# A change to a kernel

A Trainium2 kernel in Tile. Each change is traced through the code before it is run; then its result is given, and at the end why.

## The inputs

The reference program's inputs, by name, type and shape:

~~~text
x: float32 [8, 2048, 64]
adj: int32 [2048, 2048]
L0_gnn_W: float32 [64, 64]
L0_gnn_a: float32 [128, 1]
L0_gnn_node_weights: float32 [2048]
L0_gnn_node_bias: float32 [2048]
L0_gnn_ln_gamma: float32 [64]
L0_gnn_ln_beta: float32 [64]
L1_gnn_w0: float32 [1, 1]
L1_gnn_b0: float32 [1]
L1_gnn_wa: float32 [64]
L1_gnn_ba: float32 [64]
L2_gnn_W_self: float32 [64, 64]
L2_gnn_b_self: float32 [64]
L2_gnn_W_neigh: float32 [64, 64]
L2_gnn_b_neigh: float32 [64]
L2_gnn_ln_gamma: float32 [64]
L2_gnn_ln_beta: float32 [64]
L3_gnn_Wh: float32 [4, 64, 64]
L3_gnn_bh: float32 [4, 64]
L3_gnn_Wo: float32 [64, 256]
L3_gnn_bo: float32 [64]
L3_gnn_gamma: float32 [64]
L3_gnn_beta: float32 [64]
~~~

## The kernel

This version passes the check below. Parts that the changes do not touch are left out, as marked.

~~~python
from contextlib import ExitStack
import concourse.bass as bass
import concourse.tile as tile
from concourse import mybir
from concourse.masks import make_identity
from concourse._compat import with_exitstack
F32 = mybir.dt.float32
BF16 = mybir.dt.bfloat16
F16 = mybir.dt.float16
FP8 = mybir.dt.float8e4
I32 = mybir.dt.int32
U32 = mybir.dt.uint32
AF = mybir.ActivationFunctionType
ALU = mybir.AluOpType
AX = mybir.AxisListType
PSUM = bass.MemoryType.PSUM
P = 128
EPS = 1e-5
NEG = -(2.0**100)
LIFT = 60.0
LEVEL = 15.0
S_MAX = 60.0
RSQRT = float(0x5F3759DF)
@with_exitstack
def kernel_body(ctx: ExitStack, tc: tile.TileContext, ins: dict, out: bass.AP):
    nc = tc.nc
    x, adj = ins["x"], ins["adj"]
    B, N, D = x.shape
    NT = N // P
    BD = B * D
    NP = B // 2
    CW = 512
    NCH = N // CW
    TPC = CW // P
    HN = ins["L3_gnn_Wh"].shape[0]
    GN = 64
    GB = 32
    NG = P // GN
    GS = 5
    GE = GS * P
    SL = 24
    WINDOWS = [(0, 20), (10, 32), (20, 44), (32, 54), (44, 64)]
    def blocks_of(s):
        a, b = WINDOWS[s]
        return [(k, max(a, k * GB), min(b, (k + 1) * GB)) for k in range(GN // GB) if a < (k + 1) * GB and b > k * GB]
    FIRST_OF = [min(s for s in range(GS) if any(x[0] == k for x in blocks_of(s))) for k in range(GN // GB)]
    LAST_OF = [max(s for s in range(GS) if any(x[0] == k for x in blocks_of(s))) for k in range(GN // GB)]
    TOGETHER = ((0, 3), (1, 4), (2,))
    QS = [(s, x[0]) for s in range(GS) for x in blocks_of(s)]
    NQ = len(QS)
    MID = GS // 2
    FROM = [QS.index((s, WINDOWS[s][0] // GB)) * GB + WINDOWS[s][0] % GB for s in range(GS)]
    def node_block(g, k):
        return slice(g * GN + k * GB, g * GN + (k + 1) * GB)
    const = ctx.enter_context(tc.tile_pool(name="const", bufs=1))
    ident = const.tile([P, P], F32, name="ident")
# ... lines 57 to 67 left out
    def over(v, shape):
        for _ in shape[1:-1]:
            v = v.unsqueeze(1)
        return v.to_broadcast(shape)
# ... lines 72 to 80 left out
        pt = psp.tile([P, NP, P], F32, name="pt")
# ... lines 82 to 124 left out
    X = main.tile([P, NT, B, D], F32, name="X")
    deg = main.tile([P, NT], F32, name="deg")
    own_edge = main.tile([P, NT], F32, name="own_edge")
    listed = main.tile([P, NT], F32, name="listed")
    offs = main.tile([P, NT], F32, name="offs")
    ends = main.tile([P, NT], F32, name="ends")
    room = main.tile([P, 2], F32, name="room")
    SelT = main.tile([P, NT, GE], FP8, name="SelT")
    Sel = main.tile([P, NT, NG, NQ, GB], FP8, name="Sel")
    src = main.tile([P, NT, GS, NG], U32, name="src")
    bounds = main.tile([P, 3], F32, name="bounds")
    group = main.tile([P, NG], F16, name="group")
# ... lines 137 to 162 left out
        at = ap_.tile([P, N], I32, name="at", bufs=3)
# ... lines 164 to 210 left out
        held = []
# ... lines 212 to 248 left out
    before = aw.tile([P, P], F32, name="before")
    nc.gpsimd.iota(before, pattern=[[1, P]], base=0, channel_multiplier=-1, allow_small_or_imprecise_dtypes=True)
# ... lines 251 to 272 left out
    for it in range(NT):
        at = ats.pop(it) if it in ats else load(it)
        nc.scalar.dma_start(X[:, it], x[:, it * P:(it + 1) * P, :].rearrange("b p d -> p b d"))
        key = ap_.tile([P, N], F16, name="key")
        nc.vector.scalar_tensor_tensor(key, at, 0, from_end, op0=ALU.is_gt, op1=ALU.mult)
        on = ap_.tile([P, N], BF16, name="on")
        nc.scalar.activation(on, key, AF.Sign, accum_out=deg[:, it:it + 1])
        for c in range(NCH if it < DENSE else 0):
            pt = aps.tile([P, TPC, P], F32, name="pt")
# ... lines 282 to 332 left out
        nc.vector.tensor_scalar(at_, at_, float(N), None, op0=ALU.min)
# ... lines 334 to 337 left out
    wk = l0.enter_context(tc.tile_pool(name="l0k", bufs=2))
    ps_e = l0.enter_context(tc.tile_pool(name="l0pse", bufs=2, space=PSUM))
    ps_o = l0.enter_context(tc.tile_pool(name="l0pso", bufs=3, space=PSUM))
    ps_w = l0.enter_context(tc.tile_pool(name="l0psw", bufs=1, space=PSUM))
    held, zs, stats = {}, {}, {}
    def fetch(it):
        hs = wk.tile([P, GS * NG, B, D], F32, name="hs")
# ... lines 345 to 357 left out
        held[it] = hs, self_, pe
    def weights(it):
        hs, self_, pe = held[it]
# ... lines 361 to 366 left out
        held[it] = hs, self_, w, wm
    def weigh(it):
        hs, self_, w, wm = held[it]
        po = ps_o.tile([P, BD], F32, name="po")
        pd = ps_w.tile([P, B], F32, name="pd")
# ... lines 372 to 384 left out
        held[it] = po, pd
    def divide(it):
        po, pd = held.pop(it)
        rd = wk.tile([P, B], F32, name="rd")
        nc.vector.reciprocal(rd, pd)
        z = zs[it] = po.rearrange("p (b d) -> p b d", d=D)
        for b in range(B):
            nc.scalar.activation(z[:, b], z[:, b], AF.Copy, scale=rd[:, b:b + 1])
# ... lines 393 to 400 left out
        zs[it] = z, e
# ... lines 402 to 409 left out
        own = slice(it % 2 * B, it % 2 * B + B)
# ... lines 411 to 434 left out
    with ExitStack() as l1:
        wp = l1.enter_context(tc.tile_pool(name="l1w", bufs=1))
        wk = l1.enter_context(tc.tile_pool(name="l1k", bufs=2))
        pa = l1.enter_context(tc.tile_pool(name="l1pa", bufs=8, space=PSUM))
        HB = B // 2
# ... lines 440 to 452 left out
        R = wp.tile([P, NT, 3, 2, 2, HB * D], BF16, name="R")
# ... lines 454 to 472 left out
                rest = pw.tile([P, 2 * BD], F32, name="rest")
# ... lines 474 to 487 left out
                rec = wk.tile([P, HB * D], F32, name="rec")
# ... lines 489 to 497 left out
        with tc.tile_pool(name="l1r", bufs=2) as pw:
# ... lines 499 to 505 left out
        for it in range(FIRST):
            finish(it, sums[it])
        gk = l1.enter_context(tc.tile_pool(name="l1g", bufs=8))
# ... lines 509 to 537 left out
        for k, (it, jt) in enumerate(steps):
# ... lines 539 to 551 left out
    f3w = fast.enter_context(tc.tile_pool(name="f3w", bufs=1))
    recs = f3w.tile([P, NT, B], F32, name="recs")
    last_recs = f3w.tile([P, HN, B], F32, name="last_recs")
    RD = 2 * HN * NP
    recT = f3w.tile([RD, P], F32, name="recT")
    few = f3w.tile([RD, NT], F32, name="few")
# ... lines 558 to 560 left out
    def misc(shape):
        return ps_m.tile(shape, F32, name="pm")
# ... lines 563 to 566 left out
    mean_row = f3w.tile([P, P], F32, name="mean_row")
    nc.vector.memset(mean_row, 1.0 / (B * P))
    shift = f3w.tile([P, 1], F32, name="shift")
    keep = f3w.tile([P, 2], F32, name="keep")
# ... lines 571 to 575 left out
    def turn_nodes(it):
# ... lines 577 to 585 left out
    def load_weights(h):
# ... lines 587 to 590 left out
        for k in range(2):
            half = slice(k * D, (k + 1) * D)
# ... lines 593 to 595 left out
    def prepare(h):
        wb, ob = blocks[h]
        for k in range(2):
            half = slice(k * D, (k + 1) * D)
# ... lines 600 to 615 left out
    def set_shifts():
        pm = misc([P, HN])
        nc.tensor.matmul(pm, mean_row, self_sc, start=True, stop=True)
# ... lines 619 to 623 left out
    with ExitStack() as l2:
        wp = l2.enter_context(tc.tile_pool(name="l2w", bufs=1))
        wk = l2.enter_context(tc.tile_pool(name="l2k", bufs=2))
# ... lines 627 to 640 left out
        nc.vector.tensor_scalar(r_deg, deg, 1.0, None, op0=ALU.max)
# ... lines 642 to 647 left out
        with ExitStack() as turned:
            tk = turned.enter_context(tc.tile_pool(name="l2t", bufs=2))
            ps = turned.enter_context(tc.tile_pool(name="l2ps", bufs=2, space=PSUM))
            pa = turned.enter_context(tc.tile_pool(name="l2py", bufs=2, space=PSUM))
            for t in turns:
                xT = tk.tile([P, NP, P], F32, name="xT")
                transposed(xT, X[:, t], ps)
                py = pa.tile([P, NP, 2, P], F32, name="py")
# ... lines 656 to 665 left out
                rest = tk.tile([P, NP, P], F32, name="rest", bufs=3)
# ... lines 667 to 670 left out
        gk = l2.enter_context(tc.tile_pool(name="l2g", bufs=8))
        pa = l2.enter_context(tc.tile_pool(name="l2pa", bufs=4, space=PSUM))
# ... lines 673 to 685 left out
        def scaled(to, v, stats, k, b):
            rstd, nmr = stats
            own = slice(k * B + b, k * B + b + 1)
            nc.scalar.activation(to[:, b], v[:, b], AF.Identity, scale=rstd[:, own], bias=nmr[:, own])
        def both(v, stats, k, b, on_dve):
            rstd, nmr = stats
            for i, b_ in enumerate((b, b + 1, b + B // 2, b + B // 2 + 1)):
                own = slice(k * B + b_, k * B + b_ + 1)
# ... lines 694 to 751 left out
        def finish(it):
# ... lines 753 to 755 left out
            if not together:
                together.append((small.tile([P, 4, NP, 6], F32, name="l2_st")[:, 0:sizes[0]], []))
# ... lines 758 to 790 left out
        beside = {**{2 + 4 * h: (prepare, h) for h in range(HN)}, 64: (turn_nodes, 0),
# ... lines 792 to 820 left out
    ptab = dram.tile([N, 3 * BD], BF16, name="ptab")
    ktab = dram.tile([N + 1, BE], F32, name="ktab")
    no_row(ktab)
    utab = dram.tile([NT, P, BD], F32, name="utab")
    dtab = dram.tile([NT, RD, P], F32, name="dtab")
    itab = dram.tile([NT, RD, P], F32, name="itab")
    bo = rows("bo", ins["L3_gnn_bo"], f3w)
# ... lines 828 to 834 stand in the diff
        ps_m = heads.enter_context(tc.tile_pool(name="f3psm", bufs=1, space=PSUM))
        hbs = [wk.tile([P, NP, 2 * E], F32, name=f"hb{k}", bufs=1) for k in range(2)]
        for hb in hbs:
            for end in (0, 2 * E - 1):
                nc.gpsimd.memset(hb[:, :, end:end + 1], 1.0)
        Us, os, xss, xsTs, ws, pos, h2s, zs, dTs, Rs, hTs = ({} for _ in range(11))
        def quarters(W, v, hs):
            pq = ps_s.tile([P, 2, 2, 2, P], F32, name="pscore")
            for n, h in enumerate(hs):
                for k in range(2):
                    own = slice(k * D, (k + 1) * D)
                    for j in range(2):
                        to = own if j == 0 else slice((1 - k) * D, (2 - k) * D)
                        nc.tensor.matmul(pq[to, j, n].rearrange("p a n -> p (a n)"), W[own, h, own],
                                         v(h)[own, 2 * j:2 * j + 2].rearrange("p a n -> p (a n)"), start=True, stop=True)
            return pq
        def sides(it, h0):
            pu = quarters(G, lambda h: xTs[it].rearrange("p (a n) -> p a n", n=P), (h0, h0 + 1))
            if h0 == 0:
                Us[it] = wk.tile([P, NP, HN, P], F32, name="U")
            U = Us[it].rearrange("p (j a) h n -> p j a h n", j=2)
            nc.scalar.copy(U[:, :, :, h0], pu[:, :, 0])
            nc.vector.tensor_copy(U[:, :, :, h0 + 1], pu[:, :, 1])
        TURN = (0, 2, 1, 4, 3)
        steps = [(it, g, s) for it in range(NT) for g in range(NG) for s in TURN]
        OPEN, CLOSE = (0, 2), (1, 3)
        def fetch(k):
            it, g, s = steps[k]
            xss[k] = gk.tile([P, BD], F32, name="xs")
            gather(xss[k], xtab, it, s, g)
        def turn(k):
            pt = ps_t.tile([P, NP, P], F32, name="pt")
            for p in range(NP):
                nc.tensor.transpose(pt[:, p], xss[k][:, p * P:(p + 1) * P], ident)
            xsTs[k] = wk.tile([P, NP, P], F32, name="xsT", bufs=3)
            nc.scalar.copy(xsTs[k], pt)
        def score(k):
            it, g, s = steps[k]
            i0, ni = g * GN + WINDOWS[s][0], WINDOWS[s][1] - WINDOWS[s][0]
            pscore = ps_s.tile([P, 2, CW], F32, name="pscore")
            xsT = xsTs.pop(k)
            for p in range(NP):
                for k_ in range(2):
                    half = slice(k_ * D, (k_ + 1) * D)
                    f0 = p * HN * ni
                    nc.tensor.matmul(pscore[:, k_, f0:f0 + HN * ni].rearrange("p (h i) -> p h i", i=ni),
                                     xsT[half, p], Us[it][half, p, :, i0:i0 + ni], start=True, stop=True)
            w = ws[k] = wk.tile([P, 2, NP, HN, ni], F32, name="w", bufs=4)
            nc.scalar.activation(w.rearrange("p k a h i -> p k (a h i)"), pscore[:, :, 0:NP * HN * ni], AF.Exp)
            edge = Sel[:, it, g].rearrange("p q n -> p (q n)")[:, FROM[s]:FROM[s] + ni].unsqueeze(1).to_broadcast([P, NP * 2 * HN, ni])
            wt = w.rearrange("p k a h i -> p (k a h) i")
            nc.vector.scalar_tensor_tensor(wt, wt, 3.0e38, edge, op0=ALU.min, op1=ALU.mult)
        def back(k):
            it, g, s = steps[k]
            xs, w = xss.pop(k), ws.pop(k)
            for blk, a, b in blocks_of(s):
                if s == OPEN[blk]:
                    pos[it, g, blk] = ps_o.tile([P, NP, HN, GB], F32, name="po")
                po = pos[it, g, blk]
                for p in range(NP):
                    for k_ in range(2):
                        half = slice(k_ * D, (k_ + 1) * D)
                        f0 = p * P + k_ * D
                        nc.tensor.matmul(po[half, p, :, a - blk * GB:b - blk * GB], xs[:, f0:f0 + D],
                                         w[:, k_, p, :, a - WINDOWS[s][0]:b - WINDOWS[s][0]],
                                         start=(s == OPEN[blk] and p == 0), stop=(s == CLOSE[blk] and p == NP - 1))
            for blk, a, b in blocks_of(s):
                if s == CLOSE[blk]:
# ... lines 903 to 909 stand in the diff
                dTs[it] = wk.tile([2 * HN * NP, P], F32, name="dT")
                nc.sync.dma_start(dTs[it], dtab[it])
        def invert(it):
            dT = dTs.pop(it)
            rT = wk.tile([RD, P], F32, name="rT")
            nc.vector.reciprocal(rT, dT)
            nc.sync.dma_start(itab[it], rT)
            nc.vector.tensor_scalar(recT, rT, 2.0**-115, None, op0=ALU.is_ge)
            nc.vector.scalar_tensor_tensor(recT, rT, 2.0**60, recT, op0=ALU.is_le, op1=ALU.mult, accum_out=few[:, it:it + 1])
            R = Rs[it] = wk.tile([P, HN, 2, 2, P], F32, name="R", bufs=1)
            rows_of = itab[it].rearrange("(k h j a) i -> k h j (a i)", k=2, h=HN, j=2)
            for q in range(2):
                for j in range(2):
# ... lines 923 to 945 stand in the diff
                z = zs[it, h - h % 2]
                for k in range(2):
                    own = slice(k * D, (k + 1) * D)
                    for j in range(2):
                        to = own if j == 0 else slice((1 - k) * D, (2 - k) * D)
                        nc.tensor.matmul(ph[to, j, 0:2 * P], WoT[own, h, own],
                                         z[own, j, h % 2].rearrange("p a n -> p (a n)"), start=(h == 0), stop=(h == HN - 1))
            hTs[it] = wk.tile([P, 2, 2, P], F32, name="hT")
            nc.scalar.copy(hTs[it].rearrange("p j a n -> p j (a n)"), ph[:, :, 0:2 * P])
            nc.sync.dma_start(utab[it], hTs[it].rearrange("p j a n -> p (j a n)"))
        def turn_back(it):
            hT = hTs.pop(it)
            ph = misc([P, NP, P])
            for p in range(NP):
                nc.tensor.transpose(ph[:, p], hT[:, p // 2, p % 2], ident)
            h2s[it] = wk.tile([P, B, D], F32, name="h2")
            nc.scalar.copy(h2s[it].rearrange("p b d -> p (b d)"), ph.rearrange("p a n -> p (a n)"))
            with_bo(it, nc.gpsimd)
        def with_bo(it, eng):
            hb = hbs[it % 2]
            eng.tensor_tensor(hb[:, :, 1:1 + P].rearrange("p a (k d) -> p a k d", d=D), h2s[it].rearrange("p (a k) d -> p a k d", k=2),
                              over(bo, [P, NP, 2, D]), ALU.add)
            nc.sync.dma_start(ktab[it * P:(it + 1) * P, :], hb.rearrange("p a e -> p (a e)"))
            if it == 0:
                sq = wk.tile([P, BD], F32, name="h2h", bufs=1)
                nc.scalar.activation(sq, h2s[it].rearrange("p b d -> p (b d)"), AF.Square, accum_out=shift)
        def wo_products(it, h, pool=None):
            z = zs[it, h - h % 2]
            ph = pool.tile([P, NP, P], F32, name="pscore") if pool else misc([P, NP, P])
            for p in range(NP):
                nc.tensor.matmul(ph[:, p], z[:, p // 2, h % 2, p % 2], WoT[:, h], start=True, stop=True)
            return ph
        def add_head(it, h, ph):
            dst = wk.tile([P, B, D], F32, name="h2h", bufs=1) if h else wk.tile([P, B, D], F32, name="h2")
            nc.vector.tensor_tensor(dst, ph.rearrange("p a (k d) -> p (a k) d", k=2), along(last_recs[:, h]), ALU.mult)
            if h == 0:
                h2s[it] = dst
            elif h < HN - 1:
                nc.vector.tensor_tensor(h2s[it], h2s[it], dst, ALU.add)
            else:
                so_far = h2s[it]
                h2 = h2s[it] = wk.tile([P, B, D], F32, name="h2")
                HB = B // 2
                nc.vector.tensor_tensor(h2[:, 0:HB], so_far[:, 0:HB], dst[:, 0:HB], ALU.add)
# ... lines 990 to 1012 stand in the diff
            for k in range(2):
                half = slice(k * D, (k + 1) * D)
                nc.sync.dma_start(U2[it % 2][half, :, k], utab[it, half, :].rearrange("p (a n) -> p a n", n=P))
            selTb = pool.tile([P, GE], BF16, name="selTb")
            nc.scalar.activation(selTb, SelT[:, it], AF.Copy)
            self_ = pool.tile([P, NG, 2, GB], F32, name="self_", **kw)
            q = QS.index((MID, 0))
# ... lines 1020 to 1027 stand in the diff
        AHEAD = 7
        with tc.manual_schedule(engines=engines):
            for h in range(0, HN, 2):
                sides(0, h)
            turn_nodes(1)
            for k in range(AHEAD):
                fetch(k)
            turn(0)
            turn(1)
            score(0)
            for k in range(len(steps) + 1):
                if k + AHEAD < len(steps):
                    fetch(k + AHEAD)
                if k + 2 < len(steps):
                    turn(k + 2)
                it, j = divmod(k, PER)
                for f, t, *a in beside.get(j, ()):
                    if 0 <= it + t < (NT if t > 0 else NT - 1):
                        f(it + t, *a)
                if k + 1 < len(steps):
# ... lines 1048 to 1066 stand in the diff
        fk = fifth.enter_context(tc.tile_pool(name="f5k", bufs=2))
        ps_t = fifth.enter_context(tc.tile_pool(name="f5pst", bufs=2, space=PSUM))
        ps_s = fifth.enter_context(tc.tile_pool(name="f5pss", bufs=2, space=PSUM))
# ... lines 1070 to 1093 stand in the diff
            hs = hss[u] = gk.tile([P, NG, B, E], F32, name="hs")
            for g in range(NG):
                gather(hs[:, g].rearrange("p b e -> p (b e)"), ktab, it, s, g)
        def pairs(v):
            return v.rearrange("p g (a k) e -> p g a (k e)", k=2)[:, :, :, 1:1 + P]
# ... lines 1099 to 1105 stand in the diff
                    for g in range(NG):
                        nodes = slice(g * GN, (g + 1) * GN)
                        nc.tensor.matmul(pe[:, g].rearrange("p b d -> p (b d)"), selTb[nodes, s * P:(s + 1) * P],
                                         hi[nodes, q], start=(q == 0), stop=(q == 2))
                return
            hsT = hsTs[u] = fk.tile([P, NG, NP, P], F32, name="hsT", bufs=3)
            for g in range(NG):
# ... lines 1113 to 1125 stand in the diff
                nc.vector.tensor_tensor(pr.rearrange("p g (a k) d -> p g a (k d)", k=2),
                                        pes.pop(u).rearrange("p g (a k) d -> p g a (k d)", k=2), pairs(hs), ALU.mult)
                nc.vector.tensor_reduce(sc, pr.rearrange("p k b d -> p (k b) d"), AX.X, ALU.add)
                ws[u] = fk.tile([P, NG * B], F32, name="w_mid")
                nc.scalar.activation(ws[u], sc, AF.Exp, bias=shift)
                return
            k = blocks_of(s)[0][0]
            hsT = hsTs.pop(u)
            U = U2[it % 2]
            pscore = ps_s.tile([P, NG, B, GB], F32, name="ps2")
            for g in range(NG):
                nc.tensor.matmul(pscore[:, g].rearrange("p b i -> p (b i)"), nodes_of[it][1][:, s * P:(s + 1) * P],
                                 bar[:, g, k].rearrange("p b i -> p (b i)"), start=True, stop=False)
                for p in range(NP):
                    nc.tensor.matmul(pscore[:, g, 2 * p:2 * p + 2], hsT[:, g, p], U[:, p, :, node_block(g, k)],
                                     start=False, stop=(p == NP - 1))
# ... lines 1142 to 1162 stand in the diff
                                             wx[:, g, j * B // 2:(j + 1) * B // 2].rearrange("p b e -> p (b e)"), start=first, stop=last)
                return
            k = blocks_of(s)[0][0]
# ... lines 1166 to 1173 stand in the diff
            for k in range(2):
                nc.vector.reciprocal(rd[:, :, :, k], po[:, :, :, k * (2 * E - 1)])
            z = zs[it] = fk.tile([P, B, D], F32, name="z", bufs=6)
            z4 = z.rearrange("p (j a k) d -> p j a k d", j=2, a=2)
            po = po[:, :, :, 1:1 + P].rearrange("p j a (k d) -> p j a k d", d=D)
            nc.vector.tensor_tensor(z4[:, 0], po[:, 0], along(rd[:, 0]), ALU.mult)
            for k in range(2):
                nc.vector.tensor_tensor(z4[:, 1, :, 1 - k], po[:, 1, :, k], along(rd[:, 1, :, k]), ALU.mult)
            leaky(it)
        def leaky(it):
            nc.vector.scalar_tensor_tensor(zs[it], zs[it], 0.2, zs[it], op0=ALU.mult, op1=ALU.max)
        PAIRED = NT - 2
        def take_stats(it):
            stats[it] = norm_stats([zs[it], zs[it + 1]] if it < PAIRED else [zs[it]])
        def normalise(it):
            if it < PAIRED:
                rstd, nmr = stats[it - it % 2]
                own = slice(it % 2 * B, it % 2 * B + B)
                normed([zs[it]], (rstd[:, own], nmr[:, own]))
                return
            rstd, nmr = stats[it]
            for b in range(B):
                v, r, n = zs[it][:, b], rstd[:, b:b + 1], nmr[:, b:b + 1]
# ... lines 1197 to 1200 left out
        def with_gamma(it):
            z = zs[it]
            eng = nc.gpsimd if it < PAIRED else nc.vector
            eng.tensor_tensor(z, z, over(g3, z.shape), ALU.mult)
        def with_x(it):
            z = zs[it]
            eng = nc.vector if it % 2 or it >= PAIRED else nc.gpsimd
            eng.tensor_tensor(z, z, X[:, it], ALU.add)
# ... lines 1209 to 1214 stand in the diff
        sooner = {-3: [(divide, 0)], 2: [(divide, 1)], 3: [(take_stats, 0)], 4: [(normalise, 0)],
                  5: [(with_gamma, 0), (with_x, 0), (normalise, 1)], 6: [(with_gamma, 1)], 7: [(with_x, 1), (take_stats, 0)],
                  8: [(store, 0)], 9: [(store, 1)]}
        alone = {2: [divide], 3: [take_stats, normalise], 4: [with_gamma, with_x, take_stats], 5: [store]}
        PER = GS
        AHEAD = 5
        last = len(units) - 1
        with tc.manual_schedule(engines=engines):
            for u in range(AHEAD):
                fetch(u)
            turn(0)
            turn(1)
            score(0)
# ... lines 1228 to 1235 stand in the diff
                        if k % (2 * PER) == 0 and t0 * PER <= k < t1 * PER:
                            for f, n in fs:
                                f(k // PER + n)
                for j, fs in alone.items():
                    k = u - j - PER + 1
# ... lines 1241 to 1279 stand in the diff
        nc.vector.tensor_reduce(sb, pb, AX.X, ALU.add)
        nc.vector.tensor_copy(flag, sb)
        bad = nc.values_load(flag[0:1, 0:1], min_val=0, max_val=P * (5 + 5 * NT))
    fast.close()
    with tc.If(bad > 0), ExitStack() as anyway:
        main = anyway.enter_context(tc.tile_pool(name="gmain", bufs=1))
        small = anyway.enter_context(tc.tile_pool(name="gsmall", bufs=2))
        neg_id_bf = main.tile([P, P], BF16, name="neg_id_bf")
        nc.vector.tensor_scalar_mul(neg_id_bf, ident, NEG)
        minus_id = main.tile([P, P], F32, name="minus_id")
        nc.vector.tensor_scalar_mul(minus_id, ident, -1.0)
# ... lines 1291 to 1294 left out
        X = main.tile([P, NT, B, D], F32, name="X")
# ... lines 1296 to 1299 left out
        MT = main.tile([P, NT, N], FP8, name="MT")
# ... lines 1301 to 1305 left out
        with tc.tile_pool(name="adjp", bufs=3) as ap_, tc.tile_pool(name="adjps", bufs=4, space=PSUM) as aps:
            for it in range(NT):
                at = ap_.tile([P, N], I32, name="at")
                nc.sync.dma_start(at, adj[it * P:(it + 1) * P, :])
                off = ap_.tile([P, N], BF16, name="off")
                nc.vector.tensor_scalar(off, at, 0, None, op0=ALU.is_le)
                nc.vector.tensor_reduce(n_off[:, it:it + 1], off, AX.X, ALU.add)
                for c in range(NCH):
                    pt = aps.tile([P, TPC, P], F32, name="pt")
                    for k in range(TPC):
                        j0 = (c * TPC + k) * P
                        nc.tensor.matmul(pt[:, k], off[:, j0:j0 + P], ident_bf, start=True, stop=True)
                    dst = MT[:, c * TPC:(c + 1) * TPC, it * P:(it + 1) * P]
# ... lines 1319 to 1322 left out
                own = ap_.tile([P, P], F32, name="own")
                nc.vector.tensor_tensor(own, at[:, it * P:(it + 1) * P], ident, ALU.add)
                nc.vector.tensor_scalar(Md[:, it], own, 0.0, None, op0=ALU.is_le, saturate=False)
            deg = small.tile([P, NT], F32, name="deg")
# ... lines 1327 to 1332 left out
                pr = aps.tile([1, TPC, P], F32, name="pt")
# ... lines 1334 to 1359 left out
        with ExitStack() as l0:
# ... lines 1361 to 1363 left out
            ps = l0.enter_context(tc.tile_pool(name="l0ps", bufs=4, space=PSUM))
            pa = l0.enter_context(tc.tile_pool(name="l0pa", bufs=4, space=PSUM))
# ... lines 1366 to 1384 left out
                ph = ps.tile([P, NP, P], F32, name="pt")
# ... lines 1386 to 1398 left out
            pm8 = ps.tile([B, P], F32, name="pt")
# ... lines 1400 to 1402 left out
            pmb = ps.tile([P, B], F32, name="pt")
# ... lines 1404 to 1416 left out
            pc = ps.tile([1, NP, 2, D], F32, name="pt")
# ... lines 1418 to 1423 left out
            for b in range(B):
# ... lines 1425 to 1427 left out
                    pf = ps.tile([P, TPC, P], F32, name="pt")
# ... lines 1429 to 1433 left out
                for ih in range(2):
# ... lines 1435 to 1444 left out
                    for c in range(2):
# ... lines 1446 to 1448 left out
                        rec = wk.tile([D, CW], F32, name="rec", tag="t2")
# ... lines 1450 to 1452 left out
                if k == 1:
                    for c in range(NCH):
                        pt = ps.tile([P, TPC, P], F32, name="pt")
# ... lines 1456 to 1471 left out
        with ExitStack() as l1:
            wp = l1.enter_context(tc.tile_pool(name="l1w", bufs=1))
            wk = l1.enter_context(tc.tile_pool(name="l1k", bufs=2))
            ps = l1.enter_context(tc.tile_pool(name="l1ps", bufs=3, space=PSUM))
            pa = l1.enter_context(tc.tile_pool(name="l1pa", bufs=4, space=PSUM))
            HB = B // 2
# ... lines 1478 to 1482 left out
            R = wp.tile([P, NT, 2, 2, HB * D], F32, name="R")
            pc = [pa.tile([1, HB * D], F32, name="pa") for _ in range(2)]
            for t in range(NT):
# ... lines 1486 to 1491 left out
                for h in range(2):
                    hs = slice(h * HB * D, (h + 1) * HB * D)
# ... lines 1494 to 1501 left out
            shift = wp.tile([P, BD], F32, name="shift")
            for h in range(2):
# ... lines 1504 to 1506 left out
                for q in range(HB * D // P):
                    pm = ps.tile([P, P], F32, name="pm")
# ... lines 1509 to 1511 left out
                    pb = ps.tile([P, P], F32, name="pm")
# ... lines 1513 to 1520 left out
            for it in range(NT):
                A = wk.tile([P, NT, P], F32, name="A")
                edges(A, it)
                for h in range(2):
                    po = pa.tile([P, 2, HB * D], F32, name="pa")
# ... lines 1526 to 1531 left out
                    rec = wk.tile([P, HB * D], F32, name="rec")
# ... lines 1533 to 1537 left out
        with ExitStack() as l2:
            wp = l2.enter_context(tc.tile_pool(name="l2w", bufs=1))
            wk = l2.enter_context(tc.tile_pool(name="l2k", bufs=2))
            ps = l2.enter_context(tc.tile_pool(name="l2ps", bufs=2, space=PSUM))
            pa = l2.enter_context(tc.tile_pool(name="l2pa", bufs=4, space=PSUM))
# ... lines 1543 to 1565 left out
            for it in range(NT):
                A = wk.tile([P, NT, P], F32, name="A")
                edges(A, it)
                po = pa.tile([P, BD], F32, name="pa")
# ... lines 1570 to 1580 left out
        with ExitStack() as l3:
# ... lines 1582 to 1585 left out
            ps_s = l3.enter_context(tc.tile_pool(name="l3pss", bufs=3, space=PSUM))
            ps_o = l3.enter_context(tc.tile_pool(name="l3pso", bufs=2, space=PSUM))
            ps_m = l3.enter_context(tc.tile_pool(name="l3psm", bufs=1, space=PSUM))
            def misc(shape):
                return ps_m.tile(shape, F32, name="pm")
            M = wp.tile([P, NT, N], FP8, name="M")
# ... lines 1592 to 1597 left out
                    pd = ps_s.tile([P, TPC, P], F32, name="pscore")
# ... lines 1599 to 1694 left out
                    po = ps_o.tile([P, CW], F32, name="po")
                    for jt in range(NT):
                        pscore = ps_s.tile([P, CW], F32, name="pscore")
# ... lines 1698 to 1702 left out
                    rec = wk.tile([D, CW], F32, name="rec", bufs=1)
# ... lines 1704 to 1751 left out
    shape = inputs["x"].shape
# ... lines 1753 to 1757 left out
~~~

## The check

Each version is built for the chip and then run in the instruction-level simulator with its race detector on. The run must end, and the outputs must be finite and agree with the reference within bounds. A version can fail by a data race, a semaphore race, a deadlock, NaN or inf, wrong values, a read of memory that it has not written, or a refusal by the build. The simulator fills memory that was never written with NaN and refuses most reads of bytes that still belong to an earlier tile. Tile gives a tile its slot at its first write; tiles of one tag take their slots in the order in which the code first writes them, while other ready work may be reordered; a deadlock over slots is found when the kernel is built.

## Change 1, to the kernel above

~~~diff
--- before.py
+++ after.py
@@ -828,7 +828,7 @@
     b3 = rows("b3", ins["L3_gnn_beta"], f3w)
     with early, ExitStack() as heads:
         wk = heads.enter_context(tc.tile_pool(name="f3s", bufs=2))
-        gk = heads.enter_context(tc.tile_pool(name="f3g", bufs=12))
+        gk = heads.enter_context(tc.tile_pool(name="f3g", bufs=11))
         ps_t = heads.enter_context(tc.tile_pool(name="f3pst", bufs=1, space=PSUM))
         ps_s = heads.enter_context(tc.tile_pool(name="f3pss", bufs=2, space=PSUM))
         ps_o = heads.enter_context(tc.tile_pool(name="f3pso", bufs=2, space=PSUM))
@@ -903,7 +903,7 @@
                     if (g, blk) == (0, 0):
                         os[it] = wk.tile([P, HN, NP, P], F32, name="o", bufs=1)
                     nc.vector.tensor_copy(os[it][:, :, :, node_block(g, blk)].rearrange("p h a i -> p a h i"), pos.pop((it, g, blk)))
-            if (g, s) == (NG - 1, TURN[-1]):
+            if (g, s) == (NG - 1, TURN[-1]) and it < NT - 1:
                 rows_of = dtab[it].rearrange("(k n) i -> k (n i)", k=2)
                 for k_ in range(2):
                     nc.sync.dma_start(rows_of[k_:k_ + 1], os[it][k_ * D:k_ * D + 1].rearrange("p h a i -> p (h a i)"))
@@ -923,23 +923,27 @@
                     nc.sync.dma_start(R[q * D:(q + 1) * D, :, j].rearrange("p h a i -> p h (a i)"),
                                       rows_of[q if j == 0 else 1 - q, :, j].unsqueeze(0).to_broadcast([D, HN, 2 * P]))
         def last_invert(it):
-            dT = dTs.pop(it)
-            pd = ps_t.tile([P, RD], F32, name="pt")
-            nc.tensor.transpose(pd, dT, ident[0:RD, 0:RD])
-            pd = pd.rearrange("p (k h a) -> p h a k", k=2, h=HN)
+            pd = ps_s.tile([P, 2, CW], F32, name="pscore")
+            for h in range(HN):
+                for p in range(NP):
+                    for k in range(2):
+                        half = slice(k * D, (k + 1) * D)
+                        n = h * NP + p
+                        nc.tensor.matmul(pd[:, k, n:n + 1], os[it][half, h, p], keep[half, 1:2], start=True, stop=True)
+            pd = pd[:, :, 0:HN * NP].rearrange("p k (h a) -> p h a k", h=HN)
             rec = last_recs.rearrange("p h (a k) -> p h a k", k=2)
             nc.vector.reciprocal(rec[:, :, 0:2], pd[:, :, 0:2])
             for k in range(2):
                 nc.vector.reciprocal(rec[:, :, 2:4, k], pd[:, :, 2:4, 1 - k])
         def through_w(it, h0):
             pn = quarters(AT, lambda h: os[it][:, h], (h0, h0 + 1))
-            z = zs[it, h0] = wk.tile([P, 2, 2, 2, P], F32, name="z", bufs=4)
+            z = zs[it, h0] = wk.tile([P, 2, 2, 2, P], F32, name="z")
             flat = "p j h a n -> p (j h a n)"
             nc.scalar.copy(z.rearrange(flat), pn.rearrange(flat))
             nc.vector.scalar_tensor_tensor(z.rearrange(flat), z.rearrange(flat), 0.2, z.rearrange(flat), op0=ALU.mult, op1=ALU.max)
         def divide(it, h0):
             z = zs[it, h0].rearrange("p j h a n -> p j h (a n)")
-            nc.gpsimd.tensor_tensor(z, z, Rs[it][:, h0:h0 + 2].rearrange("p h j a n -> p j h (a n)"), ALU.mult)
+            nc.vector.tensor_tensor(z, z, Rs[it][:, h0:h0 + 2].rearrange("p h j a n -> p j h (a n)"), ALU.mult)
         def wo_all(it):
             ph = ps_s.tile([P, 2, CW], F32, name="pscore")
             for h in range(HN):
@@ -990,23 +994,38 @@
                 for k in range(2):
                     nc.vector.tensor_tensor(h2[:, HB + 1 - k::2], so_far[:, HB + k::2], dst[:, HB + k::2], ALU.add)
                 with_bo(it, nc.vector)
+        def turn_last(it):
+                h2 = h2s[it]
                 ph = misc([P, NP, P])
                 for p in range(NP):
                     nc.tensor.transpose(ph[:, p], h2[:, 2 * p:2 * p + 2].rearrange("p b d -> p (b d)"), ident)
                 hTs[it] = wk.tile([P, 2, 2, P], F32, name="hT")
                 nc.scalar.copy(hTs[it].rearrange("p j a n -> p (j a n)"), ph.rearrange("p a n -> p (a n)"))
                 nc.sync.dma_start(utab[it], hTs[it].rearrange("p j a n -> p (j a n)"))
-        def pieces(it):
+        def pieces(it, eng=nc.gpsimd):
             h2f = h2s[it].rearrange("p b d -> p (b d)")
             hp3 = wk.tile([P, 3, BD], BF16, name="hp3")
             rest = wk.tile([P, BD], F32, name="rest", bufs=1)
             nc.scalar.copy(hp3[:, 0], h2f)
             nc.vector.tensor_tensor(rest, h2f, hp3[:, 0], ALU.subtract)
             nc.scalar.copy(hp3[:, 1], rest)
-            nc.gpsimd.tensor_tensor(hp3[:, 2], rest, hp3[:, 1], ALU.subtract)
+            eng.tensor_tensor(hp3[:, 2], rest, hp3[:, 1], ALU.subtract)
             nc.sync.dma_start(ptab[it * P:(it + 1) * P, :], hp3.rearrange("p k n -> p (k n)"))
-            nc.gpsimd.tensor_tensor(X[:, it], X[:, it], over(b3, [P, B, D]), ALU.add)
-        nodes_of, U2 = {}, []
+            eng.tensor_tensor(X[:, it], X[:, it], over(b3, [P, B, D]), ALU.add)
+        nodes_of = {}
+        U2 = [f3w.tile([P, NP, 2, P], F32, name=f"U2_{k}") for k in range(2)]
+        bar = f3w.tile([P, NG, GN // GB, B, GB], BF16, name="bar")
+        def make_bar():
+            for k in range(2):
+                nc.gpsimd.memset(U2[k], 0.0)
+            not_own = wk.tile([P, GN], F32, name="not_own", bufs=1)
+            nc.vector.tensor_tensor(not_own, ident[:, 0:GN], ident[:, GN:P], ALU.add)
+            nc.vector.tensor_scalar(not_own, not_own, -1.0, -NEG, op0=ALU.add, op1=ALU.mult)
+            nc.vector.memset(bar, 0.0)
+            for g in range(NG):
+                own = slice(g * GN, (g + 1) * GN)
+                for k in range(GN // GB):
+                    nc.vector.tensor_copy(bar[own, g, k], not_own[own, k * GB:(k + 1) * GB].unsqueeze(1).to_broadcast([GN, B, GB]))
         def node_side(it, pool, **kw):
             hi = pool.tile([P, 3, BD], BF16, name="hi")
             nc.sync.dma_start(hi.rearrange("p k n -> p (k n)"), ptab[it * P:(it + 1) * P, :])
@@ -1020,8 +1039,8 @@
             nc.scalar.activation(self_, Sel[:, it, :, q:q + 2], AF.Copy)
             return hi, selTb, self_
         beside = {
-            0: [(divide, -2, 0)], 1: [(divide, -2, 2), (sides, 1, 0)], 2: [(through_w, -1, 0)], 3: [(invert, -1), (through_w, -1, 2)],
-            4: [(wo_all, -2)], 5: [(sides, 1, 2)], 6: [(turn_back, -2)], 7: [(pieces, -2)], 8: [(turn_nodes, 2)],
+            0: [(wo_all, -2)], 1: [(sides, 1, 0)], 2: [(through_w, -1, 0)], 3: [(invert, -1)], 4: [(through_w, -1, 2)],
+            5: [(turn_back, -2)], 6: [(sides, 1, 2)], 7: [(pieces, -2), (turn_nodes, 2)], 8: [(divide, -1, 0)], 9: [(divide, -1, 2)],
         }
         PER = NG * GS
         engines = {mybir.EngineType.PE, mybir.EngineType.Activation, mybir.EngineType.DVE, mybir.EngineType.Pool}
@@ -1048,19 +1067,24 @@
                     score(k + 1)
                 if k:
                     back(k - 1)
+                if k == 3:
+                    make_bar()
+                if k == 2 * PER + 4:
+                    pm = misc([P, 1])
+                    nc.tensor.matmul(pm, mean_row, shift, start=True, stop=True)
+                    nc.vector.tensor_scalar(shift, pm, -1.0, LEVEL, op0=ALU.mult, op1=ALU.add)
             t = NT - 1
-            divide(t - 1, 2)
             through_w(t, 0)
-            wo_all(t - 1)
             through_w(t, 2)
+            last_invert(t)
             turn_back(t - 1)
-            pieces(t - 1)
             ph = wo_products(t, 0)
-            last_invert(t)
             add_head(t, 0, ph)
             for h in range(1, HN):
                 add_head(t, h, wo_products(t, h, ps_s))
-            pieces(t)
+            turn_last(t)
+            pieces(t - 1, nc.vector)
+            pieces(t, nc.vector)
     with ExitStack() as fifth:
         fp = fifth.enter_context(tc.tile_pool(name="f5w", bufs=1))
         gk = fifth.enter_context(tc.tile_pool(name="f5g", bufs=9))
@@ -1070,24 +1094,13 @@
         ps_e = fifth.enter_context(tc.tile_pool(name="f5pse", bufs=1, space=PSUM))
         ps_o = fifth.enter_context(tc.tile_pool(name="f5pso", bufs=1, space=PSUM))
         g3 = rows("g3", ins["L3_gnn_gamma"], fp)
-        pm = ps_t.tile([P, 1], F32, name="pt")
-        nc.tensor.matmul(pm, mean_row, shift, start=True, stop=True)
-        nc.vector.tensor_scalar(shift, pm, -1.0, LEVEL, op0=ALU.mult, op1=ALU.add)
-        for k in range(2):
-            U2.append(fp.tile([P, NP, 2, P], F32, name=f"U2_{k}"))
-            nc.vector.memset(U2[k], 0.0)
         for it in range(2):
             nodes_of[it] = node_side(it, fk, bufs=2)
-        not_own = fp.tile([P, GN], F32, name="not_own")
-        nc.vector.tensor_tensor(not_own, ident[:, 0:GN], ident[:, GN:P], ALU.add)
-        nc.vector.tensor_scalar(not_own, not_own, -1.0, -NEG, op0=ALU.add, op1=ALU.mult)
-        bar = fp.tile([P, NG, GN // GB, B, GB], BF16, name="bar")
-        nc.vector.memset(bar, 0.0)
-        for g in range(NG):
-            own = slice(g * GN, (g + 1) * GN)
-            for k in range(GN // GB):
-                nc.vector.tensor_copy(bar[own, g, k], not_own[own, k * GB:(k + 1) * GB].unsqueeze(1).to_broadcast([GN, B, GB]))
-        units = [(it, s) for it in range(NT) for s in range(GS)]
+        ORDER = (0, MID, 1, 3, 4)
+        BY_ROWS = (MID, 3)
+        BEGIN = [[s for s in ORDER if k in [x[0] for x in blocks_of(s)]][0] for k in range(GN // GB)]
+        END = [[s for s in ORDER if k in [x[0] for x in blocks_of(s)]][-1] for k in range(GN // GB)]
+        units = [(it, s) for it in range(NT) for s in ORDER]
         hss, hsTs, pes, ws, wxs, zs, stats, sums = ({} for _ in range(8))
         def fetch(u):
             it, s = units[u]
@@ -1099,7 +1112,7 @@
         def turn(u):
             it, s = units[u]
             hs = hss[u]
-            if s == MID:
+            if s in BY_ROWS:
                 hi, selTb, _ = nodes_of[it]
                 pe = pes[u] = ps_e.tile([P, NG, B, D], F32, name="pe")
                 for q in range(3):
@@ -1113,13 +1126,10 @@
                 pt = ps_t.tile([P, NP, P], F32, name="pt")
                 for p in range(NP):
                     nc.tensor.transpose(pt[:, p], pairs(hs)[:, g, p], ident)
-                if g and s % 4:
-                    nc.vector.tensor_copy(hsT[:, g], pt)
-                else:
-                    nc.scalar.copy(hsT[:, g], pt)
+                nc.scalar.copy(hsT[:, g], pt)
         def score(u):
             it, s = units[u]
-            if s == MID:
+            if s in BY_ROWS:
                 hs = hss[u]
                 pr = fk.tile([P, NG, B, D], F32, name="pr", bufs=1)
                 sc = fk.tile([P, NG * B], F32, name="sc")
@@ -1142,21 +1152,29 @@
             ws[u] = fk.tile([P, NG, B, GB], F32, name="w2", bufs=3)
             nc.scalar.activation(ws[u].rearrange("p g b i -> p (g b i)"), pscore.rearrange("p g b i -> p (g b i)"), AF.Exp, bias=shift)
         def weigh(u):
-            if units[u][1] != MID:
+            it, s = units[u]
+            if s not in BY_ROWS:
+                return
+            if s != MID:
+                w = fk.tile([P, NG, B, GB], F32, name="w2", bufs=3)
+                own = Sel[:, it, :, QS.index((s, blocks_of(s)[0][0]))]
+                nc.vector.tensor_tensor(w, own.unsqueeze(2).to_broadcast(w.shape),
+                                        ws[u].rearrange("p (g b) -> p g b", g=NG).unsqueeze(3).to_broadcast(w.shape), ALU.mult)
+                ws[u] = w
                 return
             wx = wxs[u] = fk.tile([P, NG, B, E], F32, name="wx", bufs=1)
             nc.vector.tensor_tensor(wx.rearrange("p g b e -> p (g b) e"), hss[u].rearrange("p g b e -> p (g b) e"),
                                     ws[u].unsqueeze(2).to_broadcast([P, NG * B, E]), ALU.mult)
         def back(u):
             it, s = units[u]
-            if s == 0:
+            if s == ORDER[0]:
                 sums[it] = ps_o.tile([P, 2, CW], F32, name="po")
             po = sums[it][:, :, 0:B // 2 * E].rearrange("p j (b e) -> p j b e", e=E)
             hs, w = hss.pop(u), ws.pop(u)
             if s == MID:
                 self_, wx = nodes_of[it][2], wxs.pop(u)
                 for k in range(GN // GB):
-                    first, last = s == FIRST_OF[k], s == LAST_OF[k]
+                    first, last = s == BEGIN[k], s == END[k]
                     for j in range(2):
                         for g in range(NG):
                             nc.tensor.matmul(po[node_block(g, k), j].rearrange("p b e -> p (b e)"), self_[:, g, k],
@@ -1166,8 +1184,8 @@
             for t in range(B):
                 j, b = divmod(t, B // 2)
                 for g in range(NG):
-                    nc.tensor.matmul(po[node_block(g, k), j, b], w[:, g, t], hs[:, g, t], start=(s == FIRST_OF[k] and b == 0),
-                                     stop=(s == LAST_OF[k] and b == B // 2 - 1))
+                    nc.tensor.matmul(po[node_block(g, k), j, b], w[:, g, t], hs[:, g, t], start=(s == BEGIN[k] and b == 0),
+                                     stop=(s == END[k] and b == B // 2 - 1))
         def divide(it):
             po = sums.pop(it)[:, :, 0:B // 2 * E].rearrange("p j (a e) -> p j a e", e=2 * E)
             rd = recs[:, it].rearrange("p (j a k) -> p j a k", j=2, a=2)
@@ -1209,6 +1227,33 @@
         def store(it):
             normalise(it)
             nc.sync.dma_start(out[:, it * P:(it + 1) * P, :].rearrange("b p d -> p b d"), zs[it])
+        nbad = fp.tile([P, 10], F32, name="nbad")
+        chk = fp.tile([P, NT * B], BF16, name="chk")
+        def many_recs(c, rec):
+            recf = rec.rearrange("p t b -> p (t b)")
+            n = recf.shape[1]
+            nc.vector.tensor_scalar(chk[:, 0:n], recf, 2.0**-115, None, op0=ALU.is_ge)
+            nc.vector.scalar_tensor_tensor(chk[:, 0:n], recf, 2.0**60, chk[:, 0:n], op0=ALU.is_le, op1=ALU.mult, accum_out=nbad[:, c:c + 1])
+            nc.vector.tensor_scalar(nbad[:, c:c + 1], nbad[:, c:c + 1], float(n), None, op0=ALU.not_equal)
+        def look():
+            many_recs(8, last_recs)
+            nc.vector.memset(nbad[:, 9:10], 0.0)
+            nc.vector.tensor_reduce(nbad[0:RD, 9:10], few[:, 0:NT - 1], AX.X, ALU.add)
+            nc.vector.tensor_scalar(nbad[0:RD, 9:10], nbad[0:RD, 9:10], float((NT - 1) * P), None, op0=ALU.not_equal)
+            lack = fp.tile([P, 5, NT], F32, name="lack")
+            nc.vector.tensor_tensor(lack[:, 0], listed, deg, ALU.not_equal)
+            nc.vector.tensor_scalar(lack[:, 1], ends, room[:, 1:2], None, op0=ALU.is_gt)
+            nc.vector.tensor_scalar(lack[:, 3], offs, room[:, 0:1], None, op0=ALU.is_lt)
+            crowd = fp.tile([P, NG, GN], F32, name="crowd")
+            nc.vector.tensor_copy(crowd, group.unsqueeze(2).to_broadcast(crowd.shape))
+            pc = ps_t.tile([P, NT], F32, name="pt")
+            nc.tensor.matmul(pc, crowd.rearrange("p g n -> p (g n)"), deg, start=True, stop=True)
+            nc.vector.tensor_scalar(lack[:, 4], pc, float(GE), None, op0=ALU.is_gt)
+            nc.vector.tensor_scalar(lack[:, 2], own_edge, 0.0, None, op0=ALU.is_le)
+            nc.vector.tensor_reduce(nbad[:, 1:6], lack, AX.X, ALU.add)
+            nc.vector.tensor_tensor(bounds[:, 0:1], bounds[:, 0:1], bounds[:, 1:2], ALU.add)
+            nc.vector.tensor_copy(bounds[:, 1:2], bounds[:, 2:3])
+            nc.vector.tensor_scalar(nbad[:, 6:8], bounds[:, 0:2], S_MAX, 1.0, op0=ALU.is_le, op1=ALU.not_equal)
         after = {-3: [(divide, 0)], 2: [(divide, 1)], 3: [(take_stats, 0)],
                  5: [(normalise, 0)], 6: [(with_gamma, 0), (with_x, 0)], 8: [(normalise, 1)], 9: [(with_gamma, 1)],
                  10: [(with_x, 1), (take_stats, 0)], 11: [(store, 0)], 13: [(store, 1)]}
@@ -1228,8 +1273,6 @@
             for u in range(len(units) + 6):
                 if u + AHEAD <= last:
                     fetch(u + AHEAD)
-                if u + 2 <= last:
-                    turn(u + 2)
                 for plan, t0, t1 in ((after, 0, PAIRED - 2), (sooner, PAIRED - 2, PAIRED)):
                     for j, fs in plan.items():
                         k = u - j - 2 * PER + 1
@@ -1241,39 +1284,19 @@
                     if k % PER == 0 and PAIRED * PER <= k < len(units):
                         for f in fs:
                             f(k // PER)
+                if u + 2 <= last:
+                    turn(u + 2)
                 if u <= last:
                     weigh(u)
                 if u + 1 <= last:
                     score(u + 1)
                 if 1 <= u <= last + 1:
                     back(u - 1)
+                if u == 2 * PER:
+                    look()
                 if u % PER == 1 and 1 < u // PER + 1 < NT:
                     nodes_of[u // PER + 1] = node_side(u // PER + 1, fk, bufs=2)
-        nbad = fp.tile([P, 10], F32, name="nbad")
-        chk = fp.tile([P, NT * B], BF16, name="chk")
-        for c, rec in ((0, recs), (8, last_recs)):
-            recf = rec.rearrange("p t b -> p (t b)")
-            n = recf.shape[1]
-            nc.vector.tensor_scalar(chk[:, 0:n], recf, 2.0**-115, None, op0=ALU.is_ge)
-            nc.vector.scalar_tensor_tensor(chk[:, 0:n], recf, 2.0**60, chk[:, 0:n], op0=ALU.is_le, op1=ALU.mult, accum_out=nbad[:, c:c + 1])
-            nc.vector.tensor_scalar(nbad[:, c:c + 1], nbad[:, c:c + 1], float(n), None, op0=ALU.not_equal)
-        nc.vector.memset(nbad[:, 9:10], 0.0)
-        nc.vector.tensor_reduce(nbad[0:RD, 9:10], few[:, 0:NT - 1], AX.X, ALU.add)
-        nc.vector.tensor_scalar(nbad[0:RD, 9:10], nbad[0:RD, 9:10], float((NT - 1) * P), None, op0=ALU.not_equal)
-        lack = fp.tile([P, 5, NT], F32, name="lack")
-        nc.vector.tensor_tensor(lack[:, 0], listed, deg, ALU.not_equal)
-        nc.vector.tensor_scalar(lack[:, 1], ends, room[:, 1:2], None, op0=ALU.is_gt)
-        nc.vector.tensor_scalar(lack[:, 3], offs, room[:, 0:1], None, op0=ALU.is_lt)
-        crowd = fp.tile([P, NG, GN], F32, name="crowd")
-        nc.vector.tensor_copy(crowd, group.unsqueeze(2).to_broadcast(crowd.shape))
-        pc = ps_t.tile([P, NT], F32, name="pt")
-        nc.tensor.matmul(pc, crowd.rearrange("p g n -> p (g n)"), deg, start=True, stop=True)
-        nc.vector.tensor_scalar(lack[:, 4], pc, float(GE), None, op0=ALU.is_gt)
-        nc.vector.tensor_scalar(lack[:, 2], own_edge, 0.0, None, op0=ALU.is_le)
-        nc.vector.tensor_reduce(nbad[:, 1:6], lack, AX.X, ALU.add)
-        nc.vector.tensor_tensor(bounds[:, 0:1], bounds[:, 0:1], bounds[:, 1:2], ALU.add)
-        nc.vector.tensor_copy(bounds[:, 1:2], bounds[:, 2:3])
-        nc.vector.tensor_scalar(nbad[:, 6:8], bounds[:, 0:2], S_MAX, 1.0, op0=ALU.is_le, op1=ALU.not_equal)
+        many_recs(0, recs)
         pb = ps_t.tile([1, 10], F32, name="pt")
         nc.tensor.matmul(pb, ones_col, nbad, start=True, stop=True)
         sb = fp.tile([1, 1], F32, name="sb")
~~~

### Trace

1. Hunks in diff order.
- `gk` "xs" slots go 12 to 11.
- The `dtab` round trip is skipped for the last tile.
- `last_invert` becomes small matmuls of `os` against `keep[half, 1:2]` into a two-bank `pscore`.
- Tag "z" drops from 4 slots to the pool's 2; `divide` goes from Pool to DVE.
- `turn_last` is split from `add_head`; `pieces` takes an engine.
- `U2` and `bar` move to `f3w`, filled by `make_bar` at `k == 3`.
- `beside` is re-timed.
- The `shift` matmul moves to `k == 2 * PER + 4`.
- The tail is reordered: `pieces(t - 1)` now comes after all of `add_head(t, ...)`.
- Fifth part: new `ORDER`, `BY_ROWS`, `BEGIN`/`END`, a row path for s=3, `turn` placed after the plans, and `look()` at u=10.

2. "xs" with 11 slots: `fetch(k + 7)` at trip k needs the slot of step k-4. That step's `back` ran at trip k-3, so the slot is free with room to spare.

3. `last_invert`: for each h, p, k the output is `pd[:, k, n:n + 1]` with K = 64 and M = 128. Do two row tiles meet in one bank? Half 0 writes only `pd[:, 0]` and half 1 only `pd[:, 1]`. CW = 512 fp32 is 2 KiB, so k selects the bank, and the row tiles stay apart. The Trainium skill's PSUM page makes row tiles in one bank the hazard. Every matmul starts and stops by itself, so clearing bits loses no sum. The index n = h*NP+p matches `(h a)`. The contents of `keep[:, 1]` are in lines left out.

4. The skipped `dtab` for NT-1: `invert` at offset -1 is limited to tiles below NT-1 by `(NT if t > 0 else NT - 1)`. No reader of `dTs[NT-1]` remains, and `few[:, 0:NT - 1]` omits that column.

5. Tag "z", two slots, two tiles per it. PER = NG*GS = 10. For tile T, `through_w` writes at k = 10(T+1)+2 and +4, `divide` runs at +8 and +9, and `wo_all(T)` reads at 10(T+2)+0. The next "z" comes at 10(T+2)+2, after that read. At the end, k = len(steps) gives it = NT, j = 0, so `wo_all(NT-2)` runs in the loop. The tail's `through_w(t, 0)` and `(t, 2)` then find both slots released. This closes.

6. Tag "o", one slot. `os[it]` is first written by `back` when blk 0 of g = 0 closes. That is s = 1, third in TURN, so the copy runs at k = 10it+3. `through_w(it-1, 2)` now reads `os[it-1]` at j = 4, a trip later. Does the DVE copy wait in a circle? It waits for PE matmuls at k = 10it+4. Before those, PE needs turn(10it+6), whose `pt` is freed by ACT at 10it+3, and a `pscore` slot freed by the exp of score(10it+3). Neither needs that DVE copy. On per-engine order it is a stall, not a cycle.

7. The `shift` move. The new lines run at k = 2*10+4 = 24 and read `shift`: `nc.tensor.matmul(pm, mean_row, shift, ...)`. Who writes it? `with_bo`, when `it == 0`, through `accum_out=shift`, called from `turn_back(0)`. `beside` has `5: [(turn_back, -2), ...]`, so tile 0 comes at it = 2, j = 5, which is k = 25. The read is one trip earlier than the write in program order. No printed line writes `shift` sooner; lines 571 to 575 are left out and might. With no earlier writer, k = 24 reads memory never written. Even with one, k = 25 replaces the finished bias by the raw sum of squares. This is a fault that the simulator would meet, or that a wrong exp bias would show.

8. The reordered tail, for tag "h2". `wk` is "f3s" with `bufs=2`, and no "h2" call overrides that. First writes in order:
- `turn_back(t - 1)`: `h2s[t-1]`, first slot.
- `add_head(t, 0, ph)`: `dst` named "h2", second slot. `h2s[t-2]` is gone, because `pieces(t-2)` ran at it = NT-1, j = 7.
- `add_head(t, HN - 1, ...)`: `h2 = h2s[it] = wk.tile([P, B, D], F32, name="h2")`, a third tile.

Which slot can the third tile take? Its first write is `nc.vector.tensor_tensor(h2[:, 0:HB], so_far[:, 0:HB], dst[:, 0:HB], ALU.add)`. That instruction reads `so_far`, the second tile, so this slot is live. The other holds `h2s[t-1]`, whose readers include `pieces(t - 1, nc.vector)`: `nc.scalar.copy(hp3[:, 0], h2f)` and `nc.vector.tensor_tensor(rest, h2f, hp3[:, 0], ALU.subtract)`.

9. Order of those readers. In the removed text `pieces(t - 1)` stood before `ph = wo_products(t, 0)`, so the slot was released in time. It now stands after `turn_last(t)`. The tail is indented inside `with tc.manual_schedule(engines=engines)`, whose set includes DVE and Activation. If that block keeps each listed engine in written order, the DVE add waits for a release that needs a DVE subtract behind it in the same queue. PE and ACT cannot help, since the missing reader is on DVE itself. That is a cycle over slots. Only a DVE order freely rearranged by the builder would open it.

10. `hp3`, `rest`, "hT": `turn_last` takes an "hT" after `turn_back(t-1)` has read its own; `rest` has one slot with in-order use. Nothing further here.

11. `make_bar` at `k == 3`: Pool memsets and DVE copies fill `U2` and `bar` well before `node_side` DMAs into U2. The operands `ident[:, 0:GN]` and `ident[:, GN:P]` start at the same partition. No fault found.

12. Fifth part. ORDER is (0, 2, 1, 3, 4). Block 0 occurs in s = 0, 2, 1, so BEGIN 0 and END 1. Block 1 occurs in 2, 3, 4, so BEGIN 2 and END 4. The `start` and `stop` flags match that order. For s = 3, `weigh` builds "w2" from `Sel` and `ws`; `back` then uses `hs` rows with it. `look()` writes `nbad` columns 1 to 9 and `many_recs(0, recs)` writes column 0 at the end, so all ten are written.

13. Weighing. Two faults stand: the "h2" slot cycle of steps 8 and 9, and the early read of `shift` in step 7. The slot cycle is found when the kernel is built, before any simulated read, so it should be met first. The forecast is a deadlock over the two "h2" slots, with the unwritten `shift` read as the alternative if the builder gets past it.

Verdict before the run: it deadlocks (chance of passing: 4 in 100).

### Result

The version deadlocked.

~~~text
DeadlockException: Deadlock detected!
Tile h2_15080 (needed by I-15081, InstTensorTensor from kernel.py::993) is waiting for a slot of tag 'h2' (without tag= or offset=, a tile's tag is its name) of pool 'f3s' (bufs=2); all of that tag's slots are held by h2_15046, h2_15055.
If the tiles on a line above must be live at the same time, raise bufs= for their tag or give some of them another tag.
  line 1777, in kernel: with tile.TileContext(nc) as tc:
~~~

## Trying a fix

Steps 8 and 9 found it: h2_15080 is the last head's tile, first written by I-15081; h2_15046 is `turn_back(t - 1)`'s and h2_15055 `add_head(t, 0, ph)`'s. `pieces(t - 1)` must come sooner. Step 7's early `shift` read, not in the message, is mended too.

~~~diff
--- before.py
+++ after.py
@@ -1070,5 +1070,5 @@
                 if k == 3:
                     make_bar()
-                if k == 2 * PER + 4:
+                if k == 2 * PER + 6:
                     pm = misc([P, 1])
                     nc.tensor.matmul(pm, mean_row, shift, start=True, stop=True)
@@ -1081,8 +1081,8 @@
             ph = wo_products(t, 0)
             add_head(t, 0, ph)
+            pieces(t - 1, nc.vector)
             for h in range(1, HN):
                 add_head(t, h, wo_products(t, h, ps_s))
             turn_last(t)
-            pieces(t - 1, nc.vector)
             pieces(t, nc.vector)
     with ExitStack() as fifth:
~~~

All reads of tile t - 1's "h2" now precede the last head's first write on every engine, so two slots suffice, with no new space. `turn_back(0)` writes `shift` at k = 25 and its mean is taken at k = 26, so the bias is final. The remaining risks are later ones: slots in the reordered fifth part, and `keep[:, 1]`, whose values rest on left-out lines. A pass is more likely than not. Chance of passing: 80 in 100.

The patched version passed the check.

The patched version passed in the simulator; it was not run on a chip. That confirms the "h2" order; the new `shift` trip was not tested alone. The patch cures the slot cycle and gives up part of the change: `pieces(t - 1)` again comes ahead of the later heads. "`pieces(t - 1)` must come sooner" is too strong, since a third slot or a tag of its own for head 0's tile would also break the cycle.

## Why change 1 failed

The rule is in the message: a tile waits while all of its tag's slots are held. The wait becomes a cycle when, for each of those slots, a read that would release it can run only after the write that needs a slot, through the order kept on an engine or through data. That manual order keeps the DVE subtract of `pieces(t - 1)` behind the add is inferred from the code and fits the results. Before the change, `pieces(t - 1)` came ahead of `wo_products(t, 0)` and protected these lines.

On a chip. The build stops while the instructions are being ordered, so no program exists and nothing reaches a chip.

The trace in hindsight. The forecast was right, by the right cause: steps 8 and 9 decided it.

Step 9 is incomplete: "the missing reader is on DVE itself" leaves out the ACT copy in `pieces(t - 1)`, which stands behind `turn_last`'s copy and is missing as well. For that reason its last sentence is false: a DVE order freely rearranged would not open the cycle while ACT keeps its written order, since the DVE subtract reads what that ACT copy writes. Its premise about `manual_schedule` was a guess, which the results support.

Step 7 recounts correctly, but rested partly on left-out lines. No run met its fault: the first stopped in the build, and the patched version reads `shift` a trip after the write. The patched version's pass also bears out step 6, which found a stall and no cycle.

To carry over. When code is reordered so that a reader of a tile moves behind a chain allocating from the same tag, count the live tiles at each first write against `bufs`, and check whether any reader that must release a slot can run only after that write, through an engine kept in written order or through data.
